# A change to a kernel

A Trainium2 kernel in Tile for eight cores. Each change is traced through the code before it is run; then its result is given, and at the end why.

## The reference

~~~python
import numpy as np
import jax
import jax.numpy as jnp
def _softmax(x, axis=-1):
    return jax.nn.softmax(x, axis=axis)
def _gelu(x):
    return jax.nn.gelu(x, approximate=True)
def _silu(x):
    return jax.nn.silu(x)
def _sigmoid(x):
    return jax.nn.sigmoid(x)
def _layernorm(x, axis=-1, eps=1e-05):
    m = jnp.mean(x, axis=axis, keepdims=True)
    v = jnp.var(x, axis=axis, keepdims=True)
    return (x - m) / jnp.sqrt(v + eps)
def _scatter_add(tgt, idx, src, axis=0):
    return tgt.at[idx].add(src)
def _segment_sum(src, seg, n):
    return jax.ops.segment_sum(src, seg, n)
kernel_name = 'mk_xattn_ffn_d1_seqx_r4_040e11'
def setup_float32(seed: int=0):
    np.random.seed(seed)
    _w = jnp.asarray
    def _rec_inputs():
        import jax
        import jax.numpy as jnp
        _rk = jax.random.key(0)
        x = -0.0002928 + 1 * jax.random.normal(jax.random.fold_in(_rk, 1), (128, 128, 256), jnp.float32)
        _lenS = 128 - jax.random.randint(jax.random.fold_in(_rk, 7), (128,), 0, max(1, 128 // 4) + 1, jnp.int32)
        _lenS2 = 128 - jax.random.randint(jax.random.fold_in(_rk, 8), (128,), 0, max(1, 128 // 4) + 1, jnp.int32)
        _ctx_1024P = jax.random.normal(jax.random.fold_in(_rk, 11), (128, 16, 256), jnp.float32)
        _ctx_1024c = jax.random.dirichlet(jax.random.fold_in(_rk, 511), 0.3 * jnp.ones((16,), jnp.float32), (128, 128))
        _ctx_1024t = jnp.einsum('bsk,bkd->bsd', _ctx_1024c, _ctx_1024P)
        _ctx_1024t = _ctx_1024t * jax.lax.rsqrt(jnp.mean(jnp.square(_ctx_1024t)) + 1e-12) * 0.953939
        ctx_1024 = 4.13588e-05 + 0.999923 * (_ctx_1024t + 0.3 * jax.random.normal(jax.random.fold_in(_rk, 611), (128, 128, 256), jnp.float32))
        return (x, ctx_1024)
    x, ctx_1024 = _rec_inputs()
    def _L0_xattn_setup():
        import jax, jax.numpy as jnp
        import numpy as np
        HIDDEN = 256
        NUM_HEADS = 16
        HEAD_DIM = HIDDEN // NUM_HEADS
        SCALE = 1.0 / float(np.sqrt(HEAD_DIM))
        key = jax.random.key(0)
        ks = jax.random.split(key, 10)
        B, SQ, SKV = (2, 512, 1024)
        init = 0.02
        return {'query_states': jax.random.normal(ks[0], (B, SQ, HIDDEN), dtype=jnp.float32), 'key_value_states': jax.random.normal(ks[1], (B, SKV, HIDDEN), dtype=jnp.float32), 'Wq': jax.random.normal(ks[2], (HIDDEN, HIDDEN), dtype=jnp.float32) * init, 'bq': jnp.zeros((HIDDEN,), dtype=jnp.float32), 'Wk': jax.random.normal(ks[3], (HIDDEN, HIDDEN), dtype=jnp.float32) * init, 'bk': jnp.zeros((HIDDEN,), dtype=jnp.float32), 'Wv': jax.random.normal(ks[4], (HIDDEN, HIDDEN), dtype=jnp.float32) * init, 'bv': jnp.zeros((HIDDEN,), dtype=jnp.float32), 'Wo': jax.random.normal(ks[5], (HIDDEN, HIDDEN), dtype=jnp.float32) * init, 'bo': jnp.zeros((HIDDEN,), dtype=jnp.float32)}
    _L0_xattn_all = _L0_xattn_setup()
    _L0_xattn_in = {k: v for k, v in _L0_xattn_all.items() if k in ('Wq', 'bq', 'Wk', 'bk', 'Wv', 'bv', 'Wo', 'bo')}
    del _L0_xattn_all
    def _L0_ffn_setup():
        import jax, jax.numpy as jnp
        import numpy as np
        B, K, D = (128, 32, 256)
        E = 32
        H = int(D * 0.25)
        def _rsqrt_uniform(key, shape, d):
            bound = d ** (-0.5)
            return jax.random.uniform(key, shape, jnp.float32, -bound, bound)
        key = jax.random.key(0)
        ks = jax.random.split(key, 7)
        return {'x': jax.random.normal(ks[0], (B, K, D), jnp.float32), 'router_w': _rsqrt_uniform(ks[1], (E, D), D), 'router_b': _rsqrt_uniform(ks[2], (E,), D), 'weights1': _rsqrt_uniform(ks[3], (E, D, H), H), 'bias1': _rsqrt_uniform(ks[4], (E, H), H), 'weights2': _rsqrt_uniform(ks[5], (E, H, D), D), 'bias2': _rsqrt_uniform(ks[6], (E, D), D)}
    _L0_ffn_all = _L0_ffn_setup()
    _L0_ffn_in = {k: v for k, v in _L0_ffn_all.items() if k in ('router_w', 'router_b', 'weights1', 'bias1', 'weights2', 'bias2')}
    del _L0_ffn_all
    return {'x': x, 'ctx_1024': ctx_1024, 'L0_xattn_Wq': _L0_xattn_in['Wq'], 'L0_xattn_bq': _L0_xattn_in['bq'], 'L0_xattn_Wk': _L0_xattn_in['Wk'], 'L0_xattn_bk': _L0_xattn_in['bk'], 'L0_xattn_Wv': _L0_xattn_in['Wv'], 'L0_xattn_bv': _L0_xattn_in['bv'], 'L0_xattn_Wo': _L0_xattn_in['Wo'], 'L0_xattn_bo': _L0_xattn_in['bo'], 'L0_ffn_router_w': _L0_ffn_in['router_w'], 'L0_ffn_router_b': _L0_ffn_in['router_b'], 'L0_ffn_weights1': _L0_ffn_in['weights1'], 'L0_ffn_bias1': _L0_ffn_in['bias1'], 'L0_ffn_weights2': _L0_ffn_in['weights2'], 'L0_ffn_bias2': _L0_ffn_in['bias2']}
def reference_float32(x, ctx_1024, L0_xattn_Wq, L0_xattn_bq, L0_xattn_Wk, L0_xattn_bk, L0_xattn_Wv, L0_xattn_bv, L0_xattn_Wo, L0_xattn_bo, L0_ffn_router_w, L0_ffn_router_b, L0_ffn_weights1, L0_ffn_bias1, L0_ffn_weights2, L0_ffn_bias2):
    import jax
    import jax.numpy as jnp
    def _L0_xattn_ref(query_states, key_value_states, Wq, bq, Wk, bk, Wv, bv, Wo, bo):
        import jax, jax.numpy as jnp
        import numpy as np
        HIDDEN = 256
        NUM_HEADS = 16
        HEAD_DIM = HIDDEN // NUM_HEADS
        SCALE = 1.0 / float(np.sqrt(HEAD_DIM))
        B, SQ, _ = query_states.shape
        _, SKV, _ = key_value_states.shape
        q = query_states @ Wq.T + bq
        k = key_value_states @ Wk.T + bk
        v = key_value_states @ Wv.T + bv
        q = q.reshape(B, SQ, NUM_HEADS, HEAD_DIM).transpose(0, 2, 1, 3) * SCALE
        k = k.reshape(B, SKV, NUM_HEADS, HEAD_DIM).transpose(0, 2, 1, 3)
        v = v.reshape(B, SKV, NUM_HEADS, HEAD_DIM).transpose(0, 2, 1, 3)
        scores = jnp.einsum('bhqd,bhkd->bhqk', q, k)
        attn = jax.nn.softmax(scores, axis=-1)
        ctx = jnp.einsum('bhqk,bhkd->bhqd', attn, v)
        ctx = ctx.transpose(0, 2, 1, 3).reshape(B, SQ, HIDDEN)
        return ctx @ Wo.T + bo
    def _L0_ffn_ref(x, router_w, router_b, weights1, bias1, weights2, bias2):
        import jax, jax.numpy as jnp
        import numpy as np
        B, K, D = (128, 32, 256)
        E = 32
        H = int(D * 0.25)
        def _rsqrt_uniform(key, shape, d):
            bound = d ** (-0.5)
            return jax.random.uniform(key, shape, jnp.float32, -bound, bound)
        b, k, d = x.shape
        x_flat = x.reshape(-1, d)
        n = x_flat.shape[0]
        logits = x_flat @ router_w.T + router_b
        routed_idx = jnp.argmax(logits, axis=-1)
        def expert_mlp(w1, b1, w2, b2):
            h = jax.nn.relu(x_flat @ w1 + b1)
            return jax.nn.relu(h @ w2 + b2)
        y_all = jax.vmap(expert_mlp)(weights1, bias1, weights2, bias2)
        out_flat = y_all[routed_idx, jnp.arange(n)]
        return out_flat.reshape(b, k, d)
    x = x + _L0_xattn_ref(_layernorm(x, axis=-1), ctx_1024, L0_xattn_Wq, L0_xattn_bq, L0_xattn_Wk, L0_xattn_bk, L0_xattn_Wv, L0_xattn_bv, L0_xattn_Wo, L0_xattn_bo)
    x = x + _L0_ffn_ref(_layernorm(x, axis=-1), L0_ffn_router_w, L0_ffn_router_b, L0_ffn_weights1, L0_ffn_bias1, L0_ffn_weights2, L0_ffn_bias2)
    return x
_drawn_inputs = setup_float32
def setup_float32(seed=0):
    import zlib
    import numpy as np
    out = dict(_drawn_inputs(seed))
    spreads = {'L0_xattn_bq': (0.0, 0.8),
     'L0_xattn_bk': (0.0, 0.8),
     'L0_xattn_bv': (0.0, 0.1),
     'L0_xattn_bo': (0.0, 0.1)}
    factors = {'L0_xattn_Wq': 6.776, 'L0_xattn_Wk': 6.384, 'L0_ffn_bias1': 5.772}
    for name, (base, spread) in spreads.items():
        noise = np.random.default_rng([zlib.crc32(name.encode()), seed]).standard_normal(out[name].shape)
        drawn = base * np.exp(spread * noise) if base else spread * noise
        out[name] = jnp.asarray(drawn.astype(out[name].dtype))
    for name, factor in factors.items():
        out[name] = (out[name] * factor).astype(out[name].dtype)
    return out
def setup_inputs():
    return {k: jnp.asarray(v).astype(jnp.bfloat16) for k, v in setup_float32(0).items()}
def reference(**inputs):
    out = reference_float32(**{k: v.astype(jnp.float32) for k, v in inputs.items()})
    return jax.tree.map(lambda v: v.astype(jnp.bfloat16), out)
~~~

## The kernel

This version passes the check below.

~~~python
import contextlib
import numpy as np
import ml_dtypes
import concourse.bass as bass
import concourse.tile as tile
from concourse import mybir
from concourse.libnrt import PhysicalAddress
from concourse.replica_groups import get_dma_mask_from_physical, logical_to_physical_core_id
BF = mybir.dt.bfloat16
F32 = mybir.dt.float32
I32 = mybir.dt.int32
AF = mybir.ActivationFunctionType
ALU = mybir.AluOpType
AX = mybir.AxisListType
P = 128
T = 16
D = 256
E = 32
G = 4
PHASES = ((0, 8, 128), (8, 16, 128))
XROWS = 8192
ALLC = ("core_a", "core_b", "hbm")
def input_shard_spec():
    return {"x": (ALLC, None, None), "ctx_1024": (ALLC, None, None)}
def _np_bf(a):
    return np.ascontiguousarray(np.asarray(a, dtype=np.float32).astype(ml_dtypes.bfloat16))
def kernel(tc, ins, outs):
    nc = tc.nc
    out = outs[0]
    x, ctx = ins["x"], ins["ctx_1024"]
    ident_d = nc.inline_tensor(_np_bf(np.eye(P)), name="c_ident")
    tri_d = nc.inline_tensor(_np_bf(np.triu(np.ones((P, P)), 1)), name="c_tri")
    par = (np.arange(P) // 16) % 2
    mask_d = nc.inline_tensor(np.stack([par == 0, par == 1], 1).astype(np.float32), name="c_mask")
    sel = np.zeros((P, P), np.float32)
    sel[0] = 1
    sel[64] = 1
    sel_d = nc.inline_tensor(_np_bf(sel), name="c_sel")
    sel64 = np.zeros((P, P), np.float32)
    sel64[0, :64] = 1
    sel64[64, 64:] = 1
    sel64_d = nc.inline_tensor(_np_bf(sel64), name="c_sel64")
    eb = np.stack([np.arange(E) * 128, np.arange(E) * 128])
    ebase_d = nc.inline_tensor(np.tile(eb[None], (P, 1, 1)).astype(np.float32), name="c_ebase")
    with (
        tc.sbuf_pool(name="const", bufs=1) as ap,
        tc.sbuf_pool(name="wk", bufs=2) as wk,
        contextlib.ExitStack() as px_,
    ):
        ps_s = px_.enter_context(contextlib.ExitStack())
        psS = ps_s.enter_context(tc.psum_pool(name="psS", bufs=2, side="right"))
        ps_m = px_.enter_context(contextlib.ExitStack())
        pools = []
        psA = ps_m.enter_context(tc.psum_pool(name="psA", bufs=1))
        psM = ps_m.enter_context(tc.psum_pool(name="psM", bufs=3))
        xs = [nc.dram_tensor("xs_scratch%d" % k, (XROWS, D), BF) for k in range(2)]
        ys = [nc.dram_tensor("ys_scratch%d" % k, (XROWS, D), BF) for k in range(2)]
        ident = ap.tile([P, P], BF, name="ident")
        tri = ap.tile([P, P], BF, name="tri")
        ones = ap.tile([P, P], BF, name="ones")
        selt = ap.tile([P, P], BF, name="selt")
        selt64 = ap.tile([P, P], BF, name="selt64")
        mask = ap.tile([P, 2], F32, name="mask")
        ebase = ap.tile([P, 2, E], F32, name="ebase")
        w1 = ap.tile([P, E, 2, 64], BF, name="w1")
        w2 = ap.tile([P, 16, D], BF, name="w2")
        b2p = ap.tile([P, 16, D], BF, name="b2p")
        b1t = ap.tile([P, 16], F32, name="b1t")
        b1b = ap.tile([P, 16], BF, name="b1b")
        x2 = ap.tile([P, T, D], BF, name="x2")
        destf = ap.tile([P, T], F32, name="destf")
        desti = ap.tile([P, T], I32, name="desti")
        land = [ap.tile([P, 7, G * D], BF, name="land%d" % g) for g in range(4)]
        x_sb = ap.tile([P, T, D], BF, name="x_sb")
        c_sb = ap.tile([P, T, D], BF, name="c_sb")
        zt = ap.tile([P, 4 * D], BF, name="zt")
        nc.sync.dma_start(ident[:], ident_d[:, :])
        wsb = {}
        for n in ("Wq", "Wk", "Wv", "Wo"):
            wsb[n] = ap.tile([P, 2, D], BF, name="w_" + n)
        def ldw(eng, n):
            eng.dma_start(wsb[n][:], ins["L0_xattn_" + n][:, :].rearrange("(k p) d -> p k d", p=P))
        def ldx(g, n=G):
            s = slice(g * G, g * G + n)
            nc.sync.dma_start(x_sb[:, s, :], x[s, :, :].rearrange("b p d -> p b d"))
        def ldc(g, n=G):
            s = slice(g * G, g * G + n)
            nc.scalar.dma_start(c_sb[:, s, :], ctx[s, :, :].rearrange("b p d -> p b d"))
        ldx(0)
        ldc(0)
        ldw(nc.sync, "Wq")
        ldw(nc.scalar, "Wk")
        ldw(nc.scalar, "Wv")
        rw_sb = ap.tile([E, D], BF, name="rw_sb")
        nc.scalar.dma_start(rw_sb[:], ins["L0_ffn_router_w"][:, :])
        cols = {}
        cbt = ap.tile([P, 4, 2], BF, name="cbt")
        cft = ap.tile([P, 4, 2], F32, name="cft")
        for k, n in enumerate(("bq", "bk", "bv", "bo")):
            nc.gpsimd.dma_start(cbt[:, k, :], ins["L0_xattn_" + n][:].rearrange("(k p) -> p k", p=P))
            cols[n] = cft[:, k, :]
        nc.gpsimd.dma_start(mask[:], mask_d[:, :])
        ldw(nc.sync, "Wo")
        bo_bc = ap.tile([P, D], BF, name="bo_bc")
        nc.sync.dma_start(bo_bc[:], ins["L0_xattn_bo"][:].partition_broadcast(P))
        ldx(1)
        ldc(1)
        ldx(2)
        ldc(2)
        ldx(3)
        ldc(3)
        rb_bc = ap.tile([P, E], BF, name="rb_bc")
        nc.sync.dma_start(rb_bc[:], ins["L0_ffn_router_b"][:].partition_broadcast(P))
        nc.gpsimd.dma_start(tri[:], tri_d[:, :])
        nc.gpsimd.dma_start(ebase[:], ebase_d[:, :, :])
        mh = ap.tile([P, T], F32, name="mh")
        nc.vector.memset(mh[:], -0.5)
        warm = ap.tile([P, 1], F32, name="warm")
        nc.scalar.activation(warm[:], mh[:, 0:1], AF.Exp)
        nc.vector.memset(ones[:], 1.0)
        nc.vector.memset(zt[:], 0.0)
        V = ap.tile([P, T, 16, 17], BF, name="V")
        nc.vector.memset(V[:, :, :, 16:17], 1.0)
        R = ap.tile([P, T + 2, E], BF, name="R")
        nc.vector.memset(R[:], 0.0)
        def late_loads():
            for k, n in ((0, 8), (1, 8)):
                nc.sync.dma_start(
                    xs[k][0 : n * 512, :].rearrange("(q p f) d -> p q (f d)", p=P, f=4),
                    zt[:].unsqueeze(1).to_broadcast([P, n, 4 * D]),
                )
            nc.sync.dma_start(w1[:], ins["L0_ffn_weights1"][:, :, :].rearrange("e (p k) h -> p e k h", k=2))
            for q in range(2):
                nc.sync.dma_start(
                    w2[64 * q : 64 * q + 64, :, :],
                    ins["L0_ffn_weights2"][:, :, :].rearrange("(j q) h d -> q h j d", q=2)[q],
                )
                nc.sync.dma_start(
                    b2p[64 * q : 64 * q + 1, :, :],
                    ins["L0_ffn_bias2"][:, :].rearrange("(j q) d -> q j d", q=2)[q : q + 1],
                )
                nc.sync.dma_start(
                    b1b[64 * q : 64 * q + 64, :],
                    ins["L0_ffn_bias1"][:, :].rearrange("(j q) h -> q h j", q=2)[q],
                )
            nc.sync.dma_start(selt[:], sel_d[:, :])
            nc.sync.dma_start(selt64[:], sel64_d[:, :])
        wqT = ap.tile([P, 2, D], BF, name="wqT")
        wkT = ap.tile([P, 2, D], BF, name="wkT")
        wvT = ap.tile([P, 2, D], BF, name="wvT")
        woR = ap.tile([P, 2, D + E], BF, name="woR")
        rwT = ap.tile([P, 2, 2, E], BF, name="rwT")
        bop = ap.tile([P, D + E], BF, name="bop")
        bof = ap.tile([P, D + E], F32, name="bof")
        sel2 = ap.tile([P, P], BF, name="sel2")
        nc.gpsimd.memset(sel2[:], 0.0)
        nc.gpsimd.memset(sel2[0:1, :], 1.0)
        nc.gpsimd.memset(sel2[32:33, :], 1.0)
        nc.gpsimd.memset(bop[:], 0.0)
        rbf = ap.tile([P, E], F32, name="rbf")
        bqs = ap.tile([P, 2], F32, name="bqs")
        Z = ap.tile([P, T, E], F32, name="Z")
        mv1 = ap.tile([P, T, 2], F32, name="mv1")
        mv2 = ap.tile([P, T, 2], F32, name="mv2")
        rs1 = ap.tile([P, T], F32, name="rs1")
        sd1 = ap.tile([P, T], F32, name="sd1")
        nm1 = ap.tile([P, T], F32, name="nm1")
        rs2 = ap.tile([P, T], F32, name="rs2")
        sd2 = ap.tile([P, T], F32, name="sd2")
        nm2 = ap.tile([P, T], F32, name="nm2")
        M = ap.tile([P, T, E], BF, name="M")
        def mm(shape, dt):
            return psM.tile(shape, dt, name="mm")
        gb = [dict() for _ in range(4)]
        def ln1_stats(t):
            st = wk.tile([P, 6], F32, name="st")
            nc.vector.bn_stats(st[:], x_sb[:, t, :])
            nc.vector.bn_aggr(mv1[:, t, :], st[:])
        def ln1_a(g):
            ts = slice(g * G, g * G + G)
            ve = wk.tile([P, G], F32, name="ve1")
            nc.vector.tensor_scalar(ve[:], mv1[:, ts, 1], 1e-5, None, ALU.add)
            nc.vector.tensor_scalar(nm1[:, ts], mv1[:, ts, 0], -1.0, None, ALU.mult)
            nc.gpsimd.tensor_tensor(rs1[:, ts], ve[:], mh[:, 0:G], ALU.pow)
        def ln1_b(g):
            ts = slice(g * G, g * G + G)
            eng = nc.vector if g < 2 else nc.gpsimd
            eng.tensor_tensor(nm1[:, ts], nm1[:, ts], rs1[:, ts], ALU.mult)
            gb[g]["xn"] = wk.tile([P, G, D], BF, name="xn")
            for i in range(G):
                t = g * G + i
                eng.tensor_scalar(gb[g]["xn"][:, i, :], x_sb[:, t, :], rs1[:, t : t + 1], nm1[:, t : t + 1], ALU.mult, ALU.add)
        def ln1_c(g):
            ts = slice(g * G, g * G + G)
            nc.vector.scalar_tensor_tensor(sd1[:, ts], mv1[:, ts, 1], 1e-5, rs1[:, ts], ALU.add, ALU.mult)
        def tr(g, nm):
            src = gb[g]["xn"][:] if nm == "xnT" else c_sb[:, g * G : g * G + G, :]
            pt = mm([P, 2, G, P], BF)
            for dk in range(2):
                for i in range(G):
                    nc.tensor.transpose(pt[:, dk, i, :], src[:, i, dk * P : dk * P + P], ident[:])
            d = wk.tile([P, 2, G * P], BF, name=nm, bufs=3 if nm == "xnT" else 2)
            nc.vector.tensor_copy(d[:], pt[:].rearrange("p k a b -> p k (a b)"))
            gb[g][nm] = d
        def qk_mm(g, p):
            b = gb[g]
            if p == 0:
                b["qT"] = wk.tile([P, 2, 512], BF, name="qT")
                b["kT"] = [wk.tile([P, 2, 512], BF, name="kT%d" % q) for q in range(2)]
            pk = mm([P, 512], F32)
            for dk in range(2):
                nc.tensor.matmul(pk[:], wkT[:, dk, p * P : p * P + P], b["cT"][:, dk, :], start=dk == 0, stop=dk == 1)
            pq = mm([P, 512], F32)
            for dk in range(2):
                nc.tensor.matmul(pq[:], wqT[:, dk, p * P : p * P + P], b["xnT"][:, dk, :], start=dk == 0, stop=dk == 1)
            b["pk"], b["pq"] = pk, pq
        def qk_act(g, p):
            b = gb[g]
            kk = wk.tile([P, 512], BF, name="kk")
            nc.scalar.activation(kk[:], b["pk"][:], AF.Identity, bias=cols["bk"][:, p : p + 1])
            nc.scalar.activation(b["qT"][:, p, :], b["pq"][:], AF.Identity, bias=bqs[:, p : p + 1])
            b["kk"] = kk
        def qk_dve(g, p):
            b = gb[g]
            for q in range(2):
                nc.vector.tensor_scalar(b["kT"][q][:, p, :], b["kk"][:], mask[:, q : q + 1], None, ALU.mult)
        def vz_mm(g, a0):
            b = gb[g]
            pv = mm([P, 2, D], F32)
            for a in range(2):
                i = a0 * 2 + a
                for dk in range(2):
                    nc.tensor.matmul(pv[:, a, :], b["cT"][:, dk, i * P : i * P + P], wvT[:, dk, :], start=dk == 0, stop=dk == 1)
            b["pv%d" % a0] = pv
        def vz_act(g, a0):
            t = g * G + a0 * 2
            nc.scalar.copy(V[:, t : t + 2, :, 0:16], gb[g]["pv%d" % a0][:].rearrange("p a (h e) -> p a h e", e=16))
        PTs = {}
        def scores(t, rr):
            g, i = divmod(t, G)
            b = gb[g]
            tk = slice(i * P, i * P + P)
            if rr == 0:
                PTs[t] = wk.tile([P, 4, 512], BF, name="PT", bufs=3)
            ps = psS.tile([P, 2, 512], F32, name="S")
            for pp in range(2):
                for q in range(2):
                    for r2 in range(2):
                        r = rr * 2 + r2
                        nc.tensor.matmul(
                            ps[:, r2, (pp * 2 + q) * P : (pp * 2 + q) * P + P],
                            b["kT"][q][32 * r : 32 * r + 32, pp, tk],
                            b["qT"][32 * r : 32 * r + 32, pp, tk],
                            start=True, stop=True, tile_position=(32 * r, 0),
                        )
            nc.scalar.activation(PTs[t][:, rr * 2 : rr * 2 + 2, :], ps[:], AF.Exp)
        atts = {}
        avt = {}
        def av_mm(t):
            PT = PTs.pop(t)
            av = avt[t][0]
            for r in range(4):
                for pp in range(2):
                    for q in range(2):
                        h = 8 * pp + 2 * r + q
                        c0 = (pp * 2 + q) * P
                        nc.tensor.matmul(av[:, h, :], PT[:, r, c0 : c0 + P], V[:, t, h, :], start=True, stop=True)
        def av_dve(t):
            av = avt[t][0]
            rec = wk.tile([P, 16], F32, name="rec")
            nc.vector.reciprocal(rec[:], av[:, :, 16])
            att = wk.tile([P, 16, 16], BF, name="att")
            nc.vector.tensor_tensor(att[:], av[:, :, 0:16], rec[:].unsqueeze(2).to_broadcast([P, 16, 16]), ALU.mult)
            atts[t] = att
        aTs = {}
        def o1_mm(t, pt):
            af = atts.pop(t)[:].rearrange("p a b -> p (a b)")
            for dk in range(2):
                nc.tensor.transpose(pt[:, dk, :], af[:, dk * P : dk * P + P], ident[:])
        def o1_dve(t, pt):
            aT = wk.tile([P, 2, P], BF, name="aT")
            nc.vector.tensor_copy(aT[:], pt)
            aTs[t] = aT
        def a_tile(ta, to):
            bank = psA.tile([P, 512], F32, name="av")
            if ta is not None:
                avt[ta] = (bank[:, 0:272].rearrange("p (h e) -> p h e", e=17),)
            return bank[:, 384:512].bitcast(BF).rearrange("p (k c) -> p k c", c=P)
        pos = {}
        def by_pe(t):
            return True
        def pre(g):
            for i in range(G):
                t = g * G + i
                if not by_pe(t):
                    xp = wk.tile([P, D], F32, name="xp", bufs=4)
                    nc.gpsimd.tensor_tensor(xp[:], x_sb[:, t, :], bof[:, 0:D], ALU.add)
                    gb[g][i] = xp
        def o2_mm(t):
            aT = aTs.pop(t)
            g, i = divmod(t, G)
            po = mm([P, 512], F32)
            pe = by_pe(t)
            if pe:
                nc.tensor.matmul(po[:, 0 : D + E], sel2[:], bop[:], start=True, stop=False)
                nc.tensor.matmul(po[:, 0:D], ident[:], x_sb[:, t, :], start=False, stop=False)
                for dk in range(2):
                    nc.tensor.matmul(po[:, 0 : D + E], aT[:, dk, :], woR[:, dk, :], start=False, stop=dk == 1)
            else:
                for dk in range(2):
                    nc.tensor.matmul(po[:, 0:D], aT[:, dk, :], woR[:, dk, 0:D], start=dk == 0, stop=dk == 1)
                nc.tensor.matmul(po[:, D : D + E], sel2[:], bop[:, D:], start=True, stop=False)
                for dk in range(2):
                    nc.tensor.matmul(po[:, D : D + E], aT[:, dk, :], woR[:, dk, D:], start=False, stop=dk == 1)
            for dk in range(2):
                for hl in range(2):
                    nc.tensor.matmul(po[:, 288:320], gb[g]["xnT"][:, dk, i * P : i * P + P], rwT[:, dk, hl, :], start=dk + hl == 0, stop=dk + hl == 2)
            pos[t] = po
        def o2_act(t):
            if by_pe(t):
                nc.scalar.copy(x2[:, t, :], pos[t][:, 0:D])
        def o2_dve(t):
            po = pos[t]
            g, i = divmod(t, G)
            if not by_pe(t):
                nc.vector.tensor_tensor(x2[:, t, :], po[:, 0:D], gb[g].pop(i)[:], ALU.add)
            zt_ = wk.tile([P, E], F32, name="zt_")
            nc.vector.tensor_copy(zt_[:], po[:, D : D + E])
            nc.vector.scalar_tensor_tensor(Z[:, t, :], po[:, 288:320], sd1[:, t : t + 1], zt_[:], ALU.mult, ALU.add)
            st2 = wk.tile([P, 6], F32, name="st2")
            nc.vector.bn_stats(st2[:], x2[:, t, :])
            nc.vector.bn_aggr(mv2[:, t, :], st2[:])
        def phase_of(g):
            for k, (a, b_, c) in enumerate(PHASES):
                if a <= g * G < b_:
                    return k
        def r1a(g):
            ts = slice(g * G, g * G + G)
            ve = wk.tile([P, G], F32, name="ve2")
            nc.vector.tensor_scalar(ve[:], mv2[:, ts, 1], 1e-5, None, ALU.add)
            nc.vector.tensor_scalar(nm2[:, ts], mv2[:, ts, 0], -1.0, None, ALU.mult)
            nc.gpsimd.tensor_tensor(rs2[:, ts], ve[:], mh[:, 0:G], ALU.pow)
            nc.gpsimd.tensor_tensor(nm2[:, ts], nm2[:, ts], rs2[:, ts], ALU.mult)
            gb[g]["xn2"] = wk.tile([P, G, D], BF, name="xn2")
            for i in range(G):
                t = g * G + i
                eng = nc.vector if g == 3 and i % 2 else nc.gpsimd
                eng.tensor_scalar(gb[g]["xn2"][:, i, :], x2[:, t, :], rs2[:, t : t + 1], nm2[:, t : t + 1], ALU.mult, ALU.add)
        def r1b(g):
            ts = slice(g * G, g * G + G)
            val = wk.tile([P, G, E], F32, name="val")
            nc.vector.tensor_tensor(val[:], Z[:, ts, :], rs2[:, ts].unsqueeze(2).to_broadcast([P, G, E]), ALU.mult)
            nc.vector.tensor_tensor(val[:], val[:], rbf[:].unsqueeze(1).to_broadcast([P, G, E]), ALU.add)
            mx = wk.tile([P, G], F32, name="mx")
            nc.vector.tensor_reduce(mx[:], val[:], AX.X, ALU.max)
            nc.vector.tensor_tensor(M[:, ts, :], val[:], mx[:].unsqueeze(2).to_broadcast([P, G, E]), ALU.is_ge)
        def r2a(g):
            ts = slice(g * G, g * G + G)
            k = phase_of(g)
            first = g * G == PHASES[k][0]
            prt = pos[g * G + 6] if g < 3 else mm([P, 512], F32)
            prk = prt[:, 320 : 320 + G * E].rearrange("p (a b) -> p a b", b=E)
            nc.tensor.matmul(prk, tri[:], M[:, ts, :], start=True, stop=False)
            for d in range(1, G):
                nc.tensor.matmul(prk[:, d:, :], ones[:], M[:, g * G : g * G + G - d, :], start=False, stop=first and d == G - 1)
            prev = range(PHASES[k][0] // G, g)
            for g0 in prev:
                nc.tensor.matmul(prk, ones[:], R[:, g0, :].unsqueeze(1).to_broadcast([P, G, E]), start=False, stop=g0 == prev[-1])
            gb[g]["prk"] = prk
        def r2d(g):
            ts = slice(g * G, g * G + G)
            k = phase_of(g)
            prk = gb[g]["prk"]
            rk = wk.tile([P, G, E], F32, name="rk")
            nc.vector.tensor_tensor(rk[:], prk, ebase[:, k, :].unsqueeze(1).to_broadcast([P, G, E]), ALU.add)
            nc.vector.tensor_tensor(rk[:], rk[:], M[:, ts, :], ALU.mult)
            nc.vector.tensor_reduce(destf[:, ts], rk[:], AX.X, ALU.add)
            nc.vector.tensor_scalar(desti[:, ts], destf[:, ts], 0.0, float(XROWS - 1), ALU.max, ALU.min)
        def r2b(g):
            b = gb[g]
            k = phase_of(g)
            for i in range(G):
                t = g * G + i
                sc = nc.gpsimd.indirect_dma_start(
                    out=xs[k][:, :], out_offset=bass.IndirectOffsetOnAxis(ap=desti[:, t : t + 1], axis=0),
                    in_=b["xn2"][:, i, :], in_offset=None,
                )
                tc.declare_no_dep(sc.ins, group="scat%d" % k, reason="rows are disjoint")
                tc.add_to_no_dep_group("scat%d" % k, sc.ins)
        def r2c(g):
            ts = slice(g * G, g * G + G)
            with nc.allow_low_precision("counts up to 4 are exact"):
                nc.vector.tensor_reduce(R[:, g, :], M[:, ts, :].rearrange("p t e -> p e t"), AX.X, ALU.add)
        mo = {}
        regions = [c_sb[:, 4 * i : 4 * i + 4, :] for i in range(4)] + [x_sb[:, 4 * i : 4 * i + 4, :] for i in range(4)]
        def m_load(k, ch):
            rows = slice(ch * 512, ch * 512 + 512)
            xe = regions[(ch if ch < 7 else 0) if k == 0 else (ch + 1) % 8]
            eng = nc.sync if k == 0 else nc.scalar
            eng.dma_start(xe, xs[k][rows, :].rearrange("(e s) d -> s e d", s=P))
            mo[k, ch] = [xe, rows]
        def m_tr(k, ch):
            xe = mo[k, ch][0]
            px = pools[ch % len(pools)][0].tile([P, 4, 2, P], BF, name="px")
            xr = xe.rearrange("p e (d k) -> p e k d", k=2)
            for e in range(4):
                for kk in range(2):
                    nc.tensor.transpose(px[:, e, kk, :], xr[:, e, kk, :], ident[:])
            xT = wk.tile([P, 4, 2, P], BF, name="xT")
            nc.vector.tensor_copy(xT[:], px[:])
            mo[k, ch][0] = xT
        def m_g1(k, ch):
            xT = mo[k, ch][0]
            if PHASES[k][2] == 128:
                ph = pools[ch % len(pools)][1].tile([P, 2, P], F32, name="ph")
                hs = wk.tile([P, 2, P], BF, name="hs", bufs=3)
                for jj in range(2):
                    for q in range(2):
                        e = 2 * jj + q
                        for kk in range(2):
                            nc.tensor.matmul(
                                ph[64 * q : 64 * q + 64, jj, :], w1[:, ch * 4 + e, kk, :], xT[:, e, kk, :],
                                start=kk == 0, stop=kk == 1, tile_position=(0, 64 * q),
                            )
                for jj in range(2):
                    j = ch * 2 + jj
                    nc.scalar.activation(hs[:, jj, :], ph[:, jj, :], AF.Relu, bias=b1t[:, j : j + 1])
            else:
                ph = pools[ch % len(pools)][1].tile([P, 4, 64], F32, name="ph")
                hs = wk.tile([P, 4, 64], BF, name="hs64", bufs=3)
                for jj in range(4):
                    for q in range(2):
                        for kk in range(2):
                            nc.tensor.matmul(
                                ph[64 * q : 64 * q + 64, jj, :], w1[:, ch * 8 + 2 * jj + q, kk, :], xT[:, jj, kk, 64 * q : 64 * q + 64],
                                start=kk == 0, stop=kk == 1, tile_position=(0, 64 * q),
                            )
                for jj in range(4):
                    j = ch * 4 + jj
                    nc.scalar.activation(hs[:, jj, :], ph[:, jj, :], AF.Relu, bias=b1t[:, j : j + 1])
            mo[k, ch][0] = hs
        def m_g2(k, ch):
            hs, rows = mo.pop((k, ch))
            yt = [wk.tile([P, 2, D], BF, name="yt%d" % q) for q in range(2)]
            py = [pools[ch % len(pools)][2].tile([P, 2, D], F32, name="py") for _ in range(2)]
            if PHASES[k][2] == 128:
                for jj in range(2):
                    j = ch * 2 + jj
                    for st_ in range(2):
                        for q in range(2):
                            rs = slice(64 * q, 64 * q + 64)
                            lh = hs[rs, jj, :] if st_ == 0 else selt[rs, :]
                            rh = w2 if st_ == 0 else b2p
                            nc.tensor.matmul(py[q][:, jj, :], lh, rh[rs, j, :], start=st_ == 0, stop=st_ == 1, tile_position=(64 * q, 0))
            else:
                for hf in range(2):
                    for jj in range(2):
                        j = ch * 4 + hf * 2 + jj
                        for st_ in range(2):
                            for q in range(2):
                                rs = slice(64 * q, 64 * q + 64)
                                lh = hs[rs, hf * 2 + jj, :] if st_ == 0 else selt64[rs, rs]
                                rh = w2 if st_ == 0 else b2p
                                nc.tensor.matmul(py[hf][rs, jj, :], lh, rh[rs, j, :], start=st_ == 0, stop=st_ == 1, tile_position=(64 * q, 64 * q))
            nc.scalar.activation(yt[0][:], py[0][:], AF.Relu)
            nc.vector.tensor_scalar(yt[1][:], py[1][:], 0.0, None, ALU.max)
            yd = ys[k][rows, :].rearrange("(e s) d -> s e d", s=P)
            for q in range(2):
                sl = slice(q, 4, 2) if PHASES[k][2] == 128 else slice(2 * q, 2 * q + 2)
                (nc.sync if q == 1 and k == 0 else nc.scalar).dma_start(yd[:, sl, :], yt[q][:])
        ygs = {}
        def gather(t):
            yg = wk.tile([P, D], BF, name="yg", bufs=4)
            nc.gpsimd.indirect_dma_start(
                out=yg[:], out_offset=None, in_=ys[phase_of(t // G)][:, :],
                in_offset=bass.IndirectOffsetOnAxis(ap=desti[:, t : t + 1], axis=0),
            )
            ygs[t] = yg
        def gadd(t):
            nc.vector.tensor_tensor(x2[:, t, :], ygs.pop(t)[:], x2[:, t, :], ALU.add)
        def store0(g):
            nc.scalar.dma_start(
                out[g * G : g * G + G, :, :].rearrange("b p d -> p b d"), x2[:, g * G : g * G + G, :]
            )
        with tc.collective(replica_groups=[list(range(8))], shared_outs=[l[:] for l in land], sems=4) as cc:
            def send(g):
                for arm in tc.SwitchCoreId([mybir.EngineType.Pool, mybir.EngineType.SP], n=128):
                    r = arm.logical % 8
                    if r == 0:
                        if g == 0:
                            cc.wait_entry_barrier(synchronizes=[l[:] for l in land])
                        nc.sync.dma_start(
                            out[g * G : g * G + G, :, :].rearrange("b p d -> p b d"), x2[:, g * G : g * G + G, :]
                        )
                        cc.wait_inc(cc.sems[g], _expected(arm), acquire=[land[g][:]])
                        for rr in range(1, 8):
                            nc.sync.dma_start(
                                out[rr * T + g * G : rr * T + g * G + G, :, :].rearrange("b p d -> p b d"),
                                land[g][:, rr - 1, :].rearrange("p (b d) -> p b d", d=D),
                            )
                    else:
                        pa, mk = _target(arm)
                        cc.remote_dma(
                            land[g][:, r - 1, :], x2[:, g * G : g * G + G, :].rearrange("p b d -> p (b d)"),
                            remote_sem=cc.sems[g], pid=pa.pnc, routing_id=pa.rid, dma_engine_mask=mk,
                        )
            ctx_m = tc.manual_schedule()
            ctx_m.__enter__()
            for i in range(G):
                ln1_stats(i)
            ln1_a(0)
            def wtr(n, dst, sc):
                pt = mm([P, 2, D], BF)
                for dk in range(2):
                    for ok in range(2):
                        nc.tensor.transpose(pt[:, dk, ok * P : ok * P + P], wsb[n][:, ok, dk * P : dk * P + P], ident[:])
                nc.scalar.activation(dst, pt[:], AF.Copy, scale=sc)
            tr(0, "cT")
            wtr("Wk", wkT[:], 1.0)
            wtr("Wq", wqT[:], 0.25)
            wtr("Wv", wvT[:], 1.0)
            ln1_b(0)
            nc.vector.tensor_copy(cft[:], cbt[:])
            nc.vector.tensor_scalar(bqs[:], cols["bq"], 0.25, None, ALU.mult)
            tr(0, "xnT")
            for i in range(G):
                ln1_stats(G + i)
            ln1_a(1)
            qk_mm(0, 0)
            qk_act(0, 0)
            qk_dve(0, 0)
            qk_mm(0, 1)
            qk_act(0, 1)
            qk_dve(0, 1)
            nc.gpsimd.memset(b2p[:], 0.0)
            ln1_b(1)
            def prep_o():
                wtr("Wo", woR[:, :, 0:D], 1.0)
                rsum = ap.tile([E, 1], F32, name="rsum")
                nc.vector.tensor_reduce(rsum[:], rw_sb[:], AX.X, ALU.add)
                nc.vector.tensor_scalar(rsum[:], rsum[:], 1.0 / D, None, ALU.mult)
                rwc = ap.tile([E, D], F32, name="rwc")
                nc.vector.tensor_scalar(rwc[:], rw_sb[:], rsum[:], None, ALU.subtract)
                rwh = ap.tile([E, 2, D], BF, name="rwh")
                nc.vector.tensor_copy(rwh[:, 0, :], rwc[:])
                nc.vector.tensor_tensor(rwh[:, 1, :], rwc[:], rwh[:, 0, :], ALU.subtract)
                pt = mm([P, 2, 2, E], BF)
                for dk in range(2):
                    for hl in range(2):
                        nc.tensor.transpose(pt[:, dk, hl, :], rwh[:, hl, dk * P : dk * P + P], ident[0:E, 0:E])
                nc.vector.tensor_copy(rwT[:], pt[:])
                nc.vector.tensor_copy(rbf[:], rb_bc[:])
            def prep_o2():
                pm = mm([P, 2, E], F32)
                for dk in range(2):
                    for ok in range(2):
                        for hl in range(2):
                            nc.tensor.matmul(pm[:, dk, :], wsb["Wo"][:, ok, dk * P : dk * P + P], rwT[:, ok, hl, :], start=ok + hl == 0, stop=ok + hl == 2)
                nc.vector.tensor_copy(woR[:, :, D : D + E], pm[:])
                bvb = ap.tile([P, 2, P], BF, name="bvb")
                bob = ap.tile([P, 2, P], BF, name="bob")
                for k in range(2):
                    nc.vector.tensor_scalar(bvb[:, k, :], ones[:], cols["bv"][:, k : k + 1], None, ALU.mult)
                    nc.vector.tensor_scalar(bob[:, k, :], ones[:], cols["bo"][:, k : k + 1], None, ALU.mult)
                pb = mm([P, D + E], F32)
                for k in range(2):
                    nc.tensor.matmul(pb[:, 0:D], bvb[:, k, :], woR[:, k, 0:D], start=k == 0, stop=k == 1)
                for k in range(2):
                    nc.tensor.matmul(pb[:, D : D + E], bvb[:, k, :], woR[:, k, D : D + E], start=k == 0, stop=False)
                for k in range(2):
                    for hl in range(2):
                        nc.tensor.matmul(pb[:, D : D + E], bob[:, k, :], rwT[:, k, hl, :], start=False, stop=k + hl == 2)
                nc.vector.tensor_tensor(bof[:, 0:D], pb[:, 0:D], bo_bc[:], ALU.add)
                nc.vector.tensor_copy(bof[:, D : D + E], pb[:, D : D + E])
                nc.vector.tensor_copy(bop[0:1, :], bof[0:1, :])
                bl = ap.tile([P, D + E], BF, name="bl")
                nc.vector.tensor_copy(bl[32:33, :], bof[32:33, :])
                nc.vector.tensor_tensor(bop[32:33, :], bof[32:33, :], bl[32:33, :], ALU.subtract)
            NS = T + 16
            FP = {t: [] for t in range(-1, NS)}
            FA = {t: [] for t in range(-1, NS)}
            FD = {t: [] for t in range(-1, NS)}
            FQ = {t: [] for t in range(-1, NS)}
            FE = {t: [] for t in range(-1, NS)}
            FP[0] += [lambda: vz_mm(0, 0), lambda: vz_act(0, 0), lambda: vz_mm(0, 1), lambda: vz_act(0, 1)]
            FD[0] += [lambda: ln1_c(0)]
            for g in range(3):
                n = g + 1
                s0 = g * G
                FP[s0 + 0] += [lambda n=n: tr(n, "cT"), lambda n=n: tr(n, "xnT")]
                FP[s0 + 1] += [lambda n=n: qk_mm(n, 0)]
                FA[s0 + 2] += [lambda n=n: qk_act(n, 0)]
                FD[s0 + 2] += [lambda n=n: qk_dve(n, 0)]
                FP[s0 + 2] += [lambda n=n: qk_mm(n, 1)]
                FA[s0 + 3] += [lambda n=n: qk_act(n, 1)]
                FD[s0 + 3] += [lambda n=n: qk_dve(n, 1)]
                FP[s0 + 3] += [lambda n=n: vz_mm(n, 0), lambda n=n: vz_mm(n, 1)]
                FA[s0 + 4] += [lambda n=n: vz_act(n, 0), lambda n=n: vz_act(n, 1)]
                FD[s0 + 1] += [lambda n=n: ln1_c(n)]
                FQ[s0 + 4] += [lambda n=n: pre(n)]
            for i in range(4):
                FD[i // 2].append(lambda i=i: ln1_stats(8 + i))
                FD[2 + i].append(lambda i=i: ln1_stats(12 + i))
            FD[1].append(lambda: ln1_a(2))
            FQ[2].append(lambda: ln1_b(2))
            FD[5].append(lambda: ln1_a(3))
            FQ[6].append(lambda: ln1_b(3))
            FP[1].append(prep_o)
            FP[2].insert(0, prep_o2)
            FQ[1].append(lambda: pre(0))
            FD[1].append(late_loads)
            FD[8].append(lambda: nc.vector.tensor_copy(b1t[:], b1b[:]))
            F0 = {t: [] for t in range(NS)}
            for g in range(4):
                b = g * G + 7
                FD[b].insert(0, lambda g=g: r1a(g))
                FD[b + 1].insert(0, lambda g=g: r1b(g))
                FP[b + 2].insert(0, lambda g=g: r2a(g))
                FD[b + 2] += [lambda g=g: r2d(g), lambda g=g: r2c(g)]
                FQ[b + 2].append(lambda g=g: r2b(g))
            def open_pools(nm):
                pools.append(
                    tuple(px_.enter_context(tc.psum_pool(name=n + nm, bufs=b, side="right" if nm == "a" else "left")) for n, b in (("psX", 1), ("psH", 1), ("psY", 2)))
                )
            moeq = []
            def moe_step():
                c = moeq.pop(0)
                if c < 8:
                    m_tr(0, c)
                if 1 <= c <= 8:
                    m_g1(0, c - 1)
                if 3 <= c <= 10:
                    m_g2(0, c - 3)
            for t in range(T + 6):
                for f in F0[t]:
                    f()
                for f in FA[t]:
                    f()
                if t < T:
                    scores(t, 0)
                ta = t - 1 if 1 <= t <= T else None
                to = t - 2 if 2 <= t <= T + 1 else None
                if ta is not None or to is not None:
                    pt = a_tile(ta, to)
                if ta is not None:
                    av_mm(ta)
                if to is not None:
                    o1_mm(to, pt)
                if t < T:
                    scores(t, 1)
                if ta is not None:
                    av_dve(ta)
                if to is not None:
                    o1_dve(to, pt)
                if 4 <= t <= T + 3:
                    o2_dve(t - 4)
                if 3 <= t <= T + 2:
                    o2_mm(t - 3)
                    o2_act(t - 3)
                for f in FP[t]:
                    f()
                for f in FD[t]:
                    f()
                for f in FE[t]:
                    f()
                for f in FQ[t]:
                    f()
                if t == 14:
                    for c in range(7):
                        m_load(0, c)
                if t == 16:
                    ps_s.close()
                    open_pools("a")
                    moeq += range(11)
                if t >= 16 and moeq:
                    moe_step()
                    if len(moeq) == 10:
                        m_load(0, 7)
                    if moeq:
                        moe_step()
            ps_m.close()
            open_pools("b")
            while moeq:
                moe_step()
            for c in range(8):
                m_load(1, c)
            for c in range(11):
                if c < 8:
                    m_tr(1, c)
                if 1 <= c <= 8:
                    m_g1(1, c - 1)
                if c < 8:
                    gather(c)
                if 2 <= c <= 9:
                    gadd(c - 2)
                if c == 5:
                    send(0)
                if c == 9:
                    send(1)
                if 3 <= c <= 10:
                    m_g2(1, c - 3)
            for g in range(2, 4):
                for i in range(G):
                    gather(g * G + i)
                    gadd(g * G + i)
                send(g)
            ctx_m.__exit__(None, None, None)
def _phys(arm, rank):
    base = arm.logical - arm.logical % 8
    return logical_to_physical_core_id(base + rank, arm.node_id_4, trn_type="TRN2")
def _target(arm):
    ph = _phys(arm, 0)
    return PhysicalAddress.from_phys(ph, node_id=arm.node_id_4), get_dma_mask_from_physical(arm.pa.phys, ph)
def _expected(arm):
    me = arm.pa.phys
    return sum(bin(get_dma_mask_from_physical(_phys(arm, rr), me)).count("1") for rr in range(1, 8))
~~~

## The check

Each version is built for the chip and then run in the instruction-level simulator with its race detector on. The run must end, and the outputs must be finite and agree with the reference within bounds. A version can fail by a data race, a semaphore race, a deadlock, NaN or inf, wrong values, a read of memory that it has not written, or a refusal by the build. The simulator fills memory that was never written with NaN and refuses most reads of bytes that still belong to an earlier tile. Tile gives a tile its slot at its first write; tiles of one tag take their slots in the order in which the code first writes them, while other ready work may be reordered; a deadlock over slots is found when the kernel is built.

## Change 1, to the kernel above

~~~diff
--- before.py
+++ after.py
@@ -358,7 +358,7 @@
             ts = slice(g * G, g * G + G)
             k = phase_of(g)
             first = g * G == PHASES[k][0]
-            prt = pos[g * G + 6] if g < 3 else mm([P, 512], F32)
+            prt = pos[g * G + 4] if g < 3 else mm([P, 512], F32)
             prk = prt[:, 320 : 320 + G * E].rearrange("p (a b) -> p a b", b=E)
             nc.tensor.matmul(prk, tri[:], M[:, ts, :], start=True, stop=False)
             for d in range(1, G):
@@ -401,7 +401,7 @@
             mo[k, ch] = [xe, rows]
         def m_tr(k, ch):
             xe = mo[k, ch][0]
-            px = pools[ch % len(pools)][0].tile([P, 4, 2, P], BF, name="px")
+            px = (pools[ch % len(pools)][0] if pools else psM).tile([P, 4, 2, P], BF, name="px" if pools else "mm")
             xr = xe.rearrange("p e (d k) -> p e k d", k=2)
             for e in range(4):
                 for kk in range(2):
@@ -412,8 +412,8 @@
         def m_g1(k, ch):
             xT = mo[k, ch][0]
             if PHASES[k][2] == 128:
-                ph = pools[ch % len(pools)][1].tile([P, 2, P], F32, name="ph")
-                hs = wk.tile([P, 2, P], BF, name="hs", bufs=3)
+                ph = (pools[ch % len(pools)][1] if pools else psM).tile([P, 2, P], F32, name="ph" if pools else "mm")
+                hs = wk.tile([P, 2, P], BF, name="hs", bufs=4)
                 for jj in range(2):
                     for q in range(2):
                         e = 2 * jj + q
@@ -426,7 +426,7 @@
                     j = ch * 2 + jj
                     nc.scalar.activation(hs[:, jj, :], ph[:, jj, :], AF.Relu, bias=b1t[:, j : j + 1])
             else:
-                ph = pools[ch % len(pools)][1].tile([P, 4, 64], F32, name="ph")
+                ph = (pools[ch % len(pools)][1] if pools else psM).tile([P, 4, 64], F32, name="ph" if pools else "mm")
                 hs = wk.tile([P, 4, 64], BF, name="hs64", bufs=3)
                 for jj in range(4):
                     for q in range(2):
@@ -493,10 +493,10 @@
                             out[g * G : g * G + G, :, :].rearrange("b p d -> p b d"), x2[:, g * G : g * G + G, :]
                         )
                         cc.wait_inc(cc.sems[g], _expected(arm), acquire=[land[g][:]])
-                        for rr in range(1, 8):
+                        for b in range(G):
                             nc.sync.dma_start(
-                                out[rr * T + g * G : rr * T + g * G + G, :, :].rearrange("b p d -> p b d"),
-                                land[g][:, rr - 1, :].rearrange("p (b d) -> p b d", d=D),
+                                out[:, :, :].rearrange("(r t) p d -> t p r d", r=8)[g * G + b, :, 1:8, :],
+                                land[g][:, :, b * D : b * D + D],
                             )
                     else:
                         pa, mk = _target(arm)
@@ -612,34 +612,33 @@
             FD[8].append(lambda: nc.vector.tensor_copy(b1t[:], b1b[:]))
             F0 = {t: [] for t in range(NS)}
             for g in range(4):
-                b = g * G + 7
-                FD[b].insert(0, lambda g=g: r1a(g))
-                FD[b + 1].insert(0, lambda g=g: r1b(g))
-                FP[b + 2].insert(0, lambda g=g: r2a(g))
-                FD[b + 2] += [lambda g=g: r2d(g), lambda g=g: r2c(g)]
-                FQ[b + 2].append(lambda g=g: r2b(g))
+                b = g * G + 6
+                FD[b].append(lambda g=g: r1b(g))
+                FP[b + 1].insert(0, lambda g=g: r2a(g))
+                FD[b + 1].insert(0, lambda g=g: r2d(g))
+                FD[b + 1].append(lambda g=g: r2c(g))
+                FQ[b + 1].append(lambda g=g: r2b(g))
             def open_pools(nm):
                 pools.append(
                     tuple(px_.enter_context(tc.psum_pool(name=n + nm, bufs=b, side="right" if nm == "a" else "left")) for n, b in (("psX", 1), ("psH", 1), ("psY", 2)))
                 )
-            moeq = []
-            def moe_step():
-                c = moeq.pop(0)
-                if c < 8:
-                    m_tr(0, c)
-                if 1 <= c <= 8:
-                    m_g1(0, c - 1)
-                if 3 <= c <= 10:
-                    m_g2(0, c - 3)
-            for t in range(T + 6):
-                for f in F0[t]:
-                    f()
+            st = {"out": 0}
+            def moe_in(c):
+                m_tr(0, c)
+                m_g1(0, c)
+            def moe_out():
+                m_g2(0, st["out"])
+                st["out"] += 1
+            for t in range(T + 4):
+                ta = t - 1 if 1 <= t <= T else None
+                to = t - 2 if 2 <= t <= T + 1 else None
+                tp = t - 3 if 3 <= t <= T + 2 else None
+                if tp is not None:
+                    o2_act(tp)
                 for f in FA[t]:
                     f()
                 if t < T:
                     scores(t, 0)
-                ta = t - 1 if 1 <= t <= T else None
-                to = t - 2 if 2 <= t <= T + 1 else None
                 if ta is not None or to is not None:
                     pt = a_tile(ta, to)
                 if ta is not None:
@@ -652,36 +651,39 @@
                     av_dve(ta)
                 if to is not None:
                     o1_dve(to, pt)
-                if 4 <= t <= T + 3:
-                    o2_dve(t - 4)
-                if 3 <= t <= T + 2:
-                    o2_mm(t - 3)
-                    o2_act(t - 3)
+                if tp is not None:
+                    o2_dve(tp)
+                    if tp % G == G - 1:
+                        r1a(tp // G)
                 for f in FP[t]:
                     f()
+                if to is not None:
+                    o2_mm(to)
                 for f in FD[t]:
-                    f()
-                for f in FE[t]:
                     f()
                 for f in FQ[t]:
                     f()
-                if t == 14:
+                if t == 12:
                     for c in range(7):
                         m_load(0, c)
+                if t in (14, 15):
+                    moe_in(t - 14)
                 if t == 16:
                     ps_s.close()
                     open_pools("a")
-                    moeq += range(11)
-                if t >= 16 and moeq:
-                    moe_step()
-                    if len(moeq) == 10:
-                        m_load(0, 7)
-                    if moeq:
-                        moe_step()
+                    m_load(0, 7)
+                if t >= 17:
+                    moe_in(t - 15)
+                    moe_out()
+                    moe_out() if t in (17, 18) else None
             ps_m.close()
             open_pools("b")
-            while moeq:
-                moe_step()
+            for c in range(5, 8):
+                moe_in(c)
+                if st["out"] < c:
+                    moe_out()
+            while st["out"] < 8:
+                moe_out()
             for c in range(8):
                 m_load(1, c)
             for c in range(11):
~~~

### Trace

1. The hunks, in order.
- `r2a`: the borrowed PSUM bank becomes `pos[g * G + 4]` for g < 3; columns 320:448, tag "mm" (3 slots in `psM`).
- `m_tr`, `m_g1`: `px` and `ph` come from `psM` tag "mm" while `pools` is empty; `hs` gets 4 slots.
- `send`, rank 0: seven stores of `land[g]` become four, split by batch.
- Routing: `r1b`, `r2a`, `r2d`, `r2c`, `r2b` move to b = 4g+6 and b+1; `r1a` moves into the loop.
- `moe_step` and `moeq` become `moe_in` / `moe_out` with counter `st["out"]`.
- Main loop: T+4 trips. `o2_act(tp)` goes first, `o2_dve(tp)` follows with tp = t-3, `o2_mm(to)` with to = t-2 comes after `FP`. `m_load(0, 0..6)` moves from t = 14 to t = 12, `moe_in(0)` and `moe_in(1)` run at t = 14 and 15, and `m_load(0, 7)` stays at t = 16.
- The tail runs chunks 5 to 7 and drains `moe_out`.

2. `r2a`'s bank. `o2_mm(4)` runs at t = 6 and `o2_dve(4)` at t = 7. `r2a(0)` stands at `FP[7]`, position 0, after that `o2_dve`, and also after `o2_act(4)` at the head of trip 7. Does `start=True` over columns 320:448 damage anything still wanted? By the Trainium skill's PSUM page the flag clears bits over the bank, not data, and no group in that bank is still accumulating. The same holds at t = 11 for `pos[8]` and t = 15 for `pos[12]`. The reuse closes on these orders.

3. The "mm" slots at t = 7. `FP[7]` is `r2a(0)`, then `vz_mm(2,0)` and `vz_mm(2,1)`, which take two slots. `pos[4]` is held until `r2d(0)` in `FD[7]`. Then `o2_mm(5)` asks for a fourth slot before `FD[7]` in code order, with only three. Is that a cycle? `r2d(0)` is VectorE work needing only `r2a(0)` (already ahead of `o2_mm(5)` on TensorE), `ebase` and `M`. The VectorE work ahead of it, `av_dve(6)`, `o1_dve(5)` and `o2_dve(4)`, does not need `o2_mm(5)`. So `o2_mm(5)` waits for VectorE while `r2d(0)` can run: no cycle of engines. It is acyclic if the other ready work may pass the blocked matmul; how strictly `tc.manual_schedule()` holds the whole order is not in the printed lines. The same shape occurs at t = 11; at t = 15 no `vz_mm` stands there. A residual build risk remains.

4. `px` and `ph` in `psM`. `px` is 4·2·128·2 = 2048 bytes, one bank; `ph` is 2·128·4 = 1024 bytes. At t = 14 `pos[12]` is live, `px` is read by `tensor_copy` at once and `ph` by the two Relu activations at once. Three slots suffice. At t = 15, `pos[12]` ends with `r2d(2)`, `pos[13]` is live, and `px` and `ph` follow. This fits.

5. The chunk loop. Trips 14 and 15 do chunks 0 and 1. Trip 17 does `moe_in(2)` and outputs 0, 1; trip 18 does `moe_in(3)` and outputs 2, 3; trip 19 does `moe_in(4)` and output 4. In the tail c = 5 finds out = 5, not below 5; c = 6 outputs 5; c = 7 outputs 6; the drain outputs 7. Every output follows its input, and at most two or three `hs` tiles are live against 4 slots. The name `st` in `ln1_stats` is local to that function, so the dictionary is not disturbed.

6. Routing order. `r1a(0)` runs at t = 6 after `o2_dve(3)`, and `r1b(0)` at `FD[6]` follows. `r2c(0)` at `FD[7]` writes `R[:, 0]` before `r2a(1)` at t = 11. For g = 3: `r1a` at t = 18, `r1b` at `FD[18]`, `r2a` at `FP[19]`, `r2b` at `FQ[19]`, inside the 20 trips. All calls are reached.

7. Early load of `xs[0]`. `r2b(1)` scatters at `FQ[11]`, ahead of the loads at the end of t = 12, so every phase 0 row is traced before the read of `xs[0]`, and Tile orders a DRAM read after those writes. The source is complete.

8. The destinations of that load. `regions` holds four groups of `c_sb` then four groups of `x_sb`; for k = 0 and ch < 7, `xe = regions[ch]`. Chunks 0 to 3 take `c_sb`, whose last reader is `tr(3, "cT")` at `FP[8]`: dead. Chunks 4, 5 and 6 take `x_sb[:, 0:4]`, `x_sb[:, 4:8]` and `x_sb[:, 8:12]`. Who still reads tokens 8 to 11? `by_pe` always returns True, so `o2_mm(t)` runs `matmul(po[:, 0:D], ident[:], x_sb[:, t, :], ...)` to add the residual. At t = 12, to = 10, so tiles 0 to 10 are read before the load. Tile 11 is read by `o2_mm(11)` with to = 11, at t = 13, one trip after `m_load(0, 6)` was written.

9. Is the earlier placement excused by something? In the old loop `o2_mm(t - 3)` at t = 14 read tile 11 and `m_load` followed in the same trip. Now `o2_mm` has moved forward by one trip and the load by two. Tile sees a write of `x_sb[:, 8:12, :]` followed by a read of `x_sb[:, 11, :]`, and so makes the read wait for the load. That is an ordered read, hence no race, of the wrong contents: expert-chunk rows from `xs[0]` rows 3072 to 3583, zeros or normalised tokens, all finite. `x2[:, 11, :]` then holds attention output plus foreign rows instead of x. The error is of the size of x itself, about 1, over a whole batch row of every core, and it goes on into `mv2`, the scatter and the output.

10. The remaining places. `m_load(0, 7)` at t = 16 writes `regions[0]`, read last by `m_tr(0, 0)` at t = 14. In `send`, `out` viewed as t p r d and indexed gives [128, 7, 256], equal to `land[g][:, :, b*D : b*D+D]`; rr pairs with rr-1, and the four batches cover the group after the same `wait_inc`. Both close.

11. Forecast. The residual of tile 11 is overwritten in code order by `m_load(0, 6)`, and the dependency tracking fixes that order on every schedule. The only rival is a build refusing the slot order of step 3, which the traced dependencies do not make cyclic. Finite but wrong output is the expected failure.

Verdict before the run: it gives wrong values (chance of passing: 3 in 100).

### Result

The version gave wrong values.

~~~text
AssertionError: relative error 2.912294e-01 > 2e-2
assert 0.29122938568324636 < 0.02
~~~

## Trying a fix

Steps 8 and 9 found this fault. The message's 2.912294e-01 against the bound 2e-2 is the finite wrong output forecast there, from `m_load(0, 6)`. One repair is to trace that load after `o2_mm(11)`; chunks 0 to 5 may stay at t = 12.

~~~diff
--- before.py
+++ after.py
@@ -665,6 +665,8 @@
                     f()
                 if t == 12:
-                    for c in range(7):
+                    for c in range(6):
                         m_load(0, c)
+                if t == 13:
+                    m_load(0, 6)
                 if t in (14, 15):
                     moe_in(t - 14)
~~~

At t = 13 `o2_mm(11)` is traced before the new load, so tile 11 is read first. Chunks 4 and 5 overwrite only tiles 0 to 7, and chunk 6 is first used by `m_tr(0, 6)` in the tail. No tile or pool count changes, and the failing version already built. The remaining risk is a second wrong value hidden by the first; the routing and chunk order, recounted, show none. Chance of passing: 93 in 100.

The patched version passed the check.

The run confirms that the fault was the place of `m_load(0, 6)`: with it at t = 13, all else as in change 1, the outputs agree. The patched version was not run on a chip. This cures the fault. It gives up one trip of lead for chunk 6. Moving the whole loop to t = 13 would also mend it, at the cost of that lead for chunks 0 to 5. No other hunk was tested alone.

## Why change 1 failed

Tile keeps the order of the code on one buffer: a read traced after an overwrite waits for it and takes the new contents. A tile therefore holds what the code wrote last, and a chip would compute the same wrong rows. Before the change, the read of tile 11 and the load stood in the same trip, t = 14, with `o2_mm(t - 3)` written first.

The trace in hindsight. Steps 8 and 9 decided it: the load's region against the last reader of `x_sb`, trip by trip. One figure in step 9 is too wide for tile 11: rows 3072 to 3583 fill the whole region `x_sb[:, 8:12, :]`, and by `"(e s) d -> s e d"` tile 11 receives only 3072 + 3 · 128 = 3456 to 3583. Step 3 left open whether the slot order of `psM` at t = 7 can be built, since the body of `tc.manual_schedule()` is not printed. The failing version reached a numeric comparison, and the patched version passed with those lines unchanged, so no deadlock arises there.

To carry over. When a change moves a load that reuses a dead input buffer, list each region's last reader in the new loop and its trip number; an overwrite placed before that read is an ordered, silent wrong value rather than a race.
